# A change to a kernel

A Trainium2 kernel in Tile for eight cores. Each change is traced through the code before it is run; then its result is given, and at the end why.

## The inputs

From the reference program:

~~~python
kernel_name = 'mk_flamingo_gated_d1_seqx_r4_a84ed0'
~~~

The reference program's inputs, by name, type and shape, before any split over the cores:

~~~text
x: bfloat16 [1, 2048, 256]
ctx_768: bfloat16 [1, 1601, 192]
g_xattn: bfloat16 [1]
g_ffn: bfloat16 [1]
L0_xattn_Wq: bfloat16 [256, 256]
L0_xattn_bq: bfloat16 [256]
L0_xattn_Wk: bfloat16 [192, 256]
L0_xattn_bk: bfloat16 [256]
L0_xattn_Wv: bfloat16 [192, 256]
L0_xattn_bv: bfloat16 [256]
L0_xattn_W1: bfloat16 [256, 512]
L0_xattn_b1: bfloat16 [512]
L0_xattn_W2: bfloat16 [512, 256]
L0_xattn_b2: bfloat16 [256]
L0_ffn_Wg: bfloat16 [256, 16]
L0_ffn_bg: bfloat16 [16]
L0_ffn_w1: bfloat16 [16, 256, 256]
L0_ffn_b1: bfloat16 [16, 1]
L0_ffn_w2: bfloat16 [16, 256, 256]
L0_ffn_b2: bfloat16 [16, 1]
L0_ffn_w3: bfloat16 [16, 256, 256]
L0_ffn_b3: bfloat16 [16, 1]
~~~

## The kernel

This version passes the check below. Parts that the changes do not touch are left out, as marked.

~~~python
import concourse.tile as tile
from concourse import bass
from concourse import mybir
from concourse.libnrt import PhysicalAddress, get_dma_mask_from_physical, logical_to_physical_core_id
from concourse.kernels.custom_comms.mesh import tile_mesh_allgather_device
F32 = mybir.dt.float32
BF16 = mybir.dt.bfloat16
I32 = mybir.dt.int32
ALU = mybir.AluOpType
ACT = mybir.ActivationFunctionType
AX = mybir.AxisListType
GROUPS = [list(range(8))]
NTOK = 256
NKEY = 1601
KT = 13
NH = 16
NE = 16
CAP = 64
R = 24
C = 32
EPS = 1e-5
CHUNKS = ((0, 2), (2, 5))
LEAN = (0, 1, 2, 3, 4, 5, 33, 34, 37)
LIM2 = 240.0 ** 2
class CountingPE:
    def __init__(self, pe):
        self.pe, self.cols = pe, 0.0
    def matmul(self, out, lhsT, rhs, **kw):
        n = 1
        for d in rhs.shape[1:]:
            n *= d
        self.cols += n * lhsT.shape[0] / 128
        return self.pe.matmul(out, lhsT=lhsT, rhs=rhs, **kw)
    def transpose(self, out, in_, ident):
        self.cols += in_.shape[0] * in_.shape[0] / 128
        return self.pe.transpose(out, in_, ident)
def input_shard_spec():
    return {"x": (None, ("core_a", "core_b", "hbm"), None)}
def robust(tc, nc, ins, out, P, Q):
    V, S, G, T = nc.vector, nc.scalar, nc.gpsimd, nc.tensor
    C = 64
    with (
        tc.sbuf_pool(name="r_const", bufs=1) as cp,
        tc.sbuf_pool(name="r_work", bufs=1) as wp,
        tc.sbuf_pool(name="r_rot", bufs=3) as rp,
        tc.psum_pool(name="r_ps", bufs=2) as pp,
    ):
        x_sb = wp.tile([128, 2, 256], BF16, name="r_x_sb")
        nc.sync.dma_start(out=x_sb[:], in_=ins["x"][0].rearrange("(t p) d -> p t d", p=128))
        ctx_sb = wp.tile([128, KT, 192], BF16, name="r_ctx_sb")
        ctx = ins["ctx_768"][0]
        nc.scalar.dma_start(out=ctx_sb[:, 0:4, :], in_=ctx[0:512].rearrange("(k p) d -> p k d", p=128))
        wk_a = wp.tile([128, 256], BF16, name="r_wk_a")
        wk_b = wp.tile([64, 256], BF16, name="r_wk_b")
        wv_a = wp.tile([128, 256], BF16, name="r_wv_a")
        wv_b = wp.tile([65, 256], BF16, name="r_wv_b")
        wq = wp.tile([128, 2, 256], BF16, name="r_wq")
        nc.sync.dma_start(out=wk_a[:], in_=ins[P + "Wk"][0:128])
        nc.sync.dma_start(out=wk_b[:], in_=ins[P + "Wk"][128:192])
        nc.scalar.dma_start(out=wq[:], in_=ins[P + "Wq"].rearrange("(k p) d -> p k d", p=128))
        nc.sync.dma_start(out=ctx_sb[:, 4:12, :], in_=ctx[512:1536].rearrange("(k p) d -> p k d", p=128))
        nc.sync.dma_start(out=ctx_sb[0:65, 12, :], in_=ctx[1536:1601])
        nc.sync.dma_start(out=wv_a[:], in_=ins[P + "Wv"][0:128])
        nc.sync.dma_start(out=wv_b[0:64], in_=ins[P + "Wv"][128:192])
        nc.sync.dma_start(out=wv_b[64:65], in_=ins[P + "bv"].unsqueeze(0))
        bq_b = wp.tile([128, 2], BF16, name="r_bq_b")
        nc.sync.dma_start(out=bq_b[:], in_=ins[P + "bq"].rearrange("(k p) -> p k", p=128))
        gx_b = wp.tile([128, 2], BF16, name="r_gx_b")
        nc.sync.dma_start(out=gx_b[:, 0:1], in_=ins["g_xattn"].partition_broadcast(128))
        nc.sync.dma_start(out=gx_b[:, 1:2], in_=ins["g_ffn"].partition_broadcast(128))
        w1p = wp.tile([128, 4, 512], BF16, name="r_w1p")
        G.memset(w1p[:], 0.0)
        w1v = ins[P + "W1"].rearrange("(g h d) o -> h d g o", h=4, d=16)
        for h in range(4):
            nc.sync.dma_start(out=w1p[32 * h : 32 * h + 16], in_=w1v[h])
        b1c_b = wp.tile([128, 4], BF16, name="r_b1c_b")
        nc.sync.dma_start(out=b1c_b[:], in_=ins[P + "b1"].rearrange("(k p) -> p k", p=128))
        w2f = wp.tile([128, 4, 256], BF16, name="r_w2f")
        nc.sync.dma_start(out=w2f[:], in_=ins[P + "W2"].rearrange("(k p) d -> p k d", p=128))
        b2r = wp.tile([1, 256], BF16, name="r_b2r")
        nc.sync.dma_start(out=b2r[:], in_=ins[P + "b2"].unsqueeze(0))
        wg_b = wp.tile([128, 2, 16], BF16, name="r_wg_b")
        nc.sync.dma_start(out=wg_b[:], in_=ins[Q + "Wg"].rearrange("(k p) e -> p k e", p=128))
        bg_b = wp.tile([128, 1], BF16, name="r_bg_b")
        bgv = ins[Q + "bg"].unsqueeze(1)
        for s in range(8):
            nc.sync.dma_start(out=bg_b[16 * s : 16 * s + 16], in_=bgv)
        eb = wp.tile([1, 2, 16], BF16, name="r_eb")
        nc.sync.dma_start(out=eb[:, 0, :], in_=ins[Q + "b1"].rearrange("e o -> o e"))
        nc.sync.dma_start(out=eb[:, 1, :], in_=ins[Q + "b2"].rearrange("e o -> o e"))
        eb3 = wp.tile([128, 8], BF16, name="r_eb3")
        b3v = ins[Q + "b3"].rearrange("(i two) o -> two (i o)", two=2)
        for s in range(2):
            nc.sync.dma_start(out=eb3[64 * s : 64 * s + 64], in_=b3v[s].partition_broadcast(64))
        we = []
        for n in ("w1", "w2", "w3"):
            w = wp.tile([128, NE, 2, 256], BF16, name="r_e" + n)
            for h in range(2):
                nc.sync.dma_start(
                    out=w[:, 8 * h : 8 * h + 8],
                    in_=ins[Q + n][8 * h : 8 * h + 8].rearrange("e (k p) o -> p e k o", p=128),
                )
            we.append(w)
        idf = cp.tile([128, 128], F32, name="r_idf")
        G.memset(idf[:], 0.0)
        G.affine_select(out=idf[:], in_=idf[:], compare_op=ALU.not_equal, fill=1.0, base=0,
# ... lines 107 to 112 left out
        V.tensor_scalar(out=par_i[:, 1:2], in0=pi[:], scalar1=4, scalar2=1,
                        op0=ALU.logical_shift_right, op1=ALU.bitwise_and)
        par = cp.tile([128, 2], F32, name="r_par")
        V.tensor_copy(par[:, 1:2], par_i[:, 1:2])
        V.tensor_scalar(out=par[:, 0:1], in0=par[:, 1:2], scalar1=-1.0, scalar2=1.0, op0=ALU.mult, op1=ALU.add)
# ... lines 118 to 123 left out
        G.affine_select(out=smask[:], in_=smask[:], compare_op=ALU.is_ge, fill=0.0, base=0,
                        pattern=[[-16, 8], [0, 8]], channel_multiplier=1)
        G.affine_select(out=smask[:], in_=smask[:], compare_op=ALU.is_ge, fill=0.0, base=15,
                        pattern=[[16, 8], [0, 8]], channel_multiplier=-1)
        e16 = cp.tile([128, 16], F32, name="r_e16")
        V.tensor_reduce(out=e16[:], in_=idf[:].rearrange("p (s e) -> p e s", e=16), axis=AX.X, op=ALU.add)
# ... lines 130 to 316 left out
        V.tensor_scalar(out=lg[:], in0=lp[:], scalar1=bgc[:], scalar2=None, op0=ALU.add)
# ... lines 318 to 327 left out
        V.tensor_scalar(out=nmx[:], in0=send[:, 0:1], scalar1=-1.0, scalar2=None, op0=ALU.mult)
# ... lines 329 to 331 left out
        recv = wp.tile([128, 8, 72], F32, name="r_recv")
        tile_mesh_allgather_device(tc, recv[:], send[:], "R p f -> S p R f", replica_groups=GROUPS)
        gm = wp.tile([128, 1], F32, name="r_gm")
        V.tensor_reduce(out=gm[:], in_=recv[:, :, 0], axis=AX.X, op=ALU.max)
        ngm = wp.tile([128, 1], F32, name="r_ngm")
        V.tensor_scalar(out=ngm[:], in0=gm[:], scalar1=-1.0, scalar2=None, op0=ALU.mult)
        w8 = wp.tile([128, 8], F32, name="r_w8")
        S.activation(w8[:], recv[:, :, 0], ACT.Exp, bias=ngm[:])
        V.tensor_tensor(out=w8[:], in0=w8[:], in1=recv[:, :, 64], op=ALU.mult)
        den = wp.tile([128, 1], F32, name="r_den")
        V.tensor_reduce(out=den[:], in_=w8[:], axis=AX.X, op=ALU.add)
# ... lines 343 to 345 left out
        V.tensor_scalar(out=pr[:], in0=pr[:], scalar1=den[:], scalar2=None, op0=ALU.mult)
        own3 = wp.tile([128, 8, 8], F32, name="r_own3")
        V.tensor_tensor(out=own3[:], in0=send[:, 0:64].rearrange("p (s j) -> p s j", j=8), in1=smask[:], op=ALU.mult)
        own = wp.tile([128, 8], F32, name="r_own")
        V.tensor_reduce(out=own[:], in_=own3[:].rearrange("p s j -> p j s"), axis=AX.X, op=ALU.add)
        cnt = wp.tile([128, 8], F32, name="r_cnt")
        for j in range(8):
            cj = rp.tile([128, 8, 64], F32, name="r_cj")
            V.tensor_scalar(out=cj[:], in0=recv[:, :, 0:64], scalar1=own[:, j : j + 1], scalar2=0.0,
# ... lines 355 to 357 left out
        V.tensor_scalar(out=selc[:], in0=cnt[:], scalar1=float(CAP), scalar2=0.0, op0=ALU.is_lt, op1=ALU.add,
                        accum_out=sel1[:])
# ... lines 360 to 364 left out
        V.tensor_scalar(out=nm1[:], in0=np_[:, 0:1], scalar1=-1.0, scalar2=None, op0=ALU.add)
        oh = wp.tile([128, 64], F32, name="r_oh")
        thr = wp.tile([128, 1], F32, name="r_thr")
        V.tensor_scalar(out=oh[:], in0=iot[:], scalar1=nm1[:], scalar2=None, op0=ALU.is_equal)
        V.tensor_tensor(out=oh[:], in0=oh[:], in1=send[:, 0:64], op=ALU.mult)
        V.tensor_reduce(out=thr[:], in_=oh[:], axis=AX.X, op=ALU.add)
        has = wp.tile([128, 1], F32, name="r_has")
        V.tensor_scalar(out=has[:], in0=nm1[:], scalar1=0.0, scalar2=None, op0=ALU.is_ge)
        msk = wp.tile([128, 256], F32, name="r_msk")
        V.tensor_scalar(out=msk[:], in0=lg[:], scalar1=thr[:], scalar2=has[:], op0=ALU.is_ge, op1=ALU.mult)
        cum = wp.tile([128, 256], F32, name="r_cum")
        V.tensor_tensor_scan(out=cum[:], data0=on256[:], data1=msk[:], initial=0.0, op0=ALU.mult, op1=ALU.add)
        slot = wp.tile([128, 256], F32, name="r_slot")
        V.tensor_tensor(out=slot[:], in0=cum[:], in1=msk[:], op=ALU.mult)
# ... lines 379 to 387 left out
        V.tensor_scalar(out=io1[:], in0=iot[:], scalar1=1.0, scalar2=None, op0=ALU.add)
# ... lines 389 to 392 left out
        xs = wp.tile([128, 2, 1024], BF16, name="r_xs")
        h1 = wp.tile([128, 2, 1024], BF16, name="r_h1")
# ... lines 395 to 404 left out
        V.tensor_scalar(out=vt[:], in0=vps[:, :, 0], scalar1=low[:, 0:1], scalar2=None, op0=ALU.mult)
        V.scalar_tensor_tensor(out=vs[:], in0=vps[:, :, 1], scalar=low[:, 1:2], in1=vt[:], op0=ALU.mult, op1=ALU.add)
        for c in range(2):
# ... lines 408 to 414 left out
            V.tensor_copy(xs[:, :, cs], gp[:])
            src = xs
            for l, dst in ((0, h1), (1, h2)):
# ... lines 418 to 470 left out
def fast(tc, nc, ins, out, P, Q, flag):
    V, S, G, T = nc.vector, nc.scalar, nc.gpsimd, CountingPE(nc.tensor)
# ... lines 473 to 479 left out
    ):
# ... lines 481 to 500 left out
        G.affine_select(out=idb[:], in_=idb[:], compare_op=ALU.not_equal, fill=1.0, base=0,
                        pattern=[[-1, 128]], channel_multiplier=1)
        pid = G.partition_id()
        ctx_own = wp.tile([128, 192], BF16, name="ctx_own")
        G.dma_start(out=ctx_own[:], in_=ctx[bass.ds(pid * 128 + 512, 128)])
# ... lines 506 to 547 left out
        G.affine_select(out=tri[:], in_=onb[:, 0:128], compare_op=ALU.is_ge, fill=0.0, base=0,
                        pattern=[[1, 128]], channel_multiplier=-1)
# ... lines 550 to 594 left out
        recv = wp.tile([128, 8, 28], F32, name="recv")
# ... lines 596 to 614 left out
        with tc.psum_pool(name="ps", bufs=2) as pp:
# ... lines 616 to 782 left out
            def scores(n, hf, us):
                sc = big([128, 2, 4, 128], F32, "sc")
                for h in range(2):
                    for i, u in enumerate(us):
# ... lines 787 to 791 left out
                        if n in LEAN:
# ... lines 793 to 1075 left out
            own = wp.tile([128, 3], F32, name="own")
            with tc.collective(replica_groups=GROUPS, shared_outs=[recv[:]], sems=1) as cc:
                cc.remote_dma_broadcast_einops(recv[:], send[:], remote_sem=cc.sems[0], repeat="R p f -> S p R f")
                V.tensor_tensor(out=own3[:], in0=send[:, 1:25].rearrange("p (j s) -> p j s", s=8),
                                in1=smask[:].unsqueeze(1).to_broadcast([128, 3, 8]), op=ALU.mult)
                V.tensor_reduce(out=own[:], in_=own3[:], axis=AX.X, op=ALU.add)
                t1.keep()
                t1.lnx()
                cc.wait_inc(cc.sems[0], 16, acquire=[recv[:]])
        with tc.psum_pool(name="px", bufs=8, reuse_waits="tile") as px:
# ... lines 1086 to 1099 left out
            den = wp.tile([16, 1], F32, name="den")
            lden = wp.tile([16, 1], F32, name="lden")
            cc_ = wp.tile([16, 1], F32, name="cc_")
            pa = wp.tile([128, 2, 16], F32, name="pa")
            prb = wp.tile([128, 2, 16], BF16, name="prb")
            xs = wp.tile([128, 2, 512], BF16, name="xs")
            h1 = wp.tile([128, 2, 512], BF16, name="h1")
            h2 = wp.tile([128, 2, 512], BF16, name="h2")
            ST = wp.tile([128, 4, 256], BF16, name="ST")
            yS = wp.tile([128, 4, 256], BF16, name="yS")
            vt = wp.tile([128, 4, 4], F32, name="vt")
            vs = wp.tile([128, 4], F32, name="vs")
            b3v = wp.tile([128, 4], F32, name="b3v")
            l24s = wp.tile([128, 8], F32, name="l24s")
            l24 = wp.tile([128, 1], F32, name="l24")
            cnt4 = wp.tile([128, 1], F32, name="cnt4")
            fl1 = wp.tile([128, 1], F32, name="fl1")
            flm = wp.tile([128, 2], F32, name="flm")
            flb = wp.tile([128, 1], BF16, name="flb")
            res = [wp.tile([128, 256], BF16, name=f"res{t}") for t in range(2)]
            lps = {}
            def bias(h):
                for m in range(2):
                    b = bank([128, 2, 256], F32, "lps")
                    T.matmul(b[:], lhsT=onb[:, 0:128], rhs=ebr[:, h].rearrange("p l e s -> p l (e s)"),
                             start=True, stop=False, skip_group_check=True)
                    lps[0, h, m], lps[1, 1 - h, m] = b[:, 0, :], b[:, 1, :]
            def onehot(h):
                for t in range(2):
                    V.tensor_tensor(out=Sb[:, t, 8 * h : 8 * h + 8], in0=io1[:].unsqueeze(1).to_broadcast([128, 8, C]),
                                    in1=rk[:, t, 8 * h : 8 * h + 8].unsqueeze(2).to_broadcast([128, 8, C]),
                                    op=ALU.is_equal)
            def gather(h):
                gp = []
                for d in range(2):
                    gp.append(bank([128, 256], F32, "gp"))
                    for t in range(2):
                        T.matmul(gp[d][:], lhsT=xb[:, t, d * 128 : d * 128 + 128],
                                 rhs=Sb[:, t, 8 * h : 8 * h + 8, :].rearrange("p e s -> p (e s)"),
                                 start=(t == 0), stop=(t == 1), skip_group_check=True)
                return gp
            def layer(l, h, src, dst):
                cs = slice(256 * h, 256 * h + 256)
                for m in range(2):
                    for e in range(8):
                        for k in range(2):
                            T.matmul(lps[l, h, m][:, C * e : C * e + C],
                                     lhsT=we[l][:, 8 * h + e, k, m * 128 : m * 128 + 128],
                                     rhs=src[:, k, 256 * h + C * e : 256 * h + C * e + C],
                                     start=False, stop=(k == 1), skip_group_check=True)
                    if m == 0:
                        S.activation(dst[:, m, cs], lps[l, h, m][:], ACT.Relu)
                    else:
                        V.tensor_scalar(out=dst[:, m, cs], in0=lps[l, h, m][:], scalar1=0.0, scalar2=None, op0=ALU.max)
            def back(h):
                stp = bank([128, 2, 256], BF16, "stp")
                for i in range(2):
                    for t in range(2):
                        I = 2 * h + i
                        T.transpose(stp[:, i, t * 128 : t * 128 + 128],
                                    Sb[:, t, 4 * I : 4 * I + 4, :].rearrange("p e s -> p (e s)"), idb[:])
                V.tensor_copy(ST[:, 2 * h : 2 * h + 2, :], stp[:])
            def last(h):
                for i in range(2):
                    y3 = bank([128, 256], F32, "y3")
                    I = 2 * h + i
                    for k in range(2):
                        for e in range(4):
                            T.matmul(y3[32 * e : 32 * e + 32, :],
                                     lhsT=h2[:, k, 128 * I + C * e : 128 * I + C * e + C],
                                     rhs=we[2][:, 4 * I + e, k, :], start=(k == 0), stop=(k == 1),
                                     skip_group_check=True)
                    if i == 0:
                        V.tensor_scalar(out=yS[:, I, :], in0=y3[:], scalar1=b3c[:, I : I + 1],
                                        scalar2=vs[:, I : I + 1], op0=ALU.add, op1=ALU.mult)
                    else:
                        S.activation(yS[:, I, :], y3[:], ACT.Identity, scale=vs[:, I : I + 1], bias=b3v[:, I : I + 1])
            bias(0)
            bias(1)
            wmx = bank([128, 512], F32, "wmx")
            warm(wmx, 768)
            for j in range(3):
                cj = rp.tile([128, 8, 24], F32, name="cj")
                V.tensor_scalar(out=cj[:], in0=recv[:, :, 1:25], scalar1=own[:, j : j + 1], scalar2=0.0,
                                op0=ALU.is_gt, op1=ALU.add, accum_out=cnt[:, j : j + 1])
            V.tensor_scalar(out=selc[:], in0=cnt[:], scalar1=float(CAP), scalar2=0.0, op0=ALU.is_lt, op1=ALU.add,
                            accum_out=selb[:])
            np_ = bank([16, 1], F32, "np_")
            T.matmul(np_[:], lhsT=esum[:], rhs=selb[:], start=True, stop=True)
            warm(wmx, 512)
            V.tensor_reduce(out=gm[:], in_=recv[0:16, :, 1], axis=AX.X, op=ALU.max)
            V.tensor_scalar(out=ngm[:], in0=gm[:], scalar1=-1.0, scalar2=None, op0=ALU.mult)
            S.activation(w8[:], recv[0:16, :, 1], ACT.Exp, bias=ngm[:])
            V.scalar_tensor_tensor(out=oh[:], in0=iot[0:16], scalar=np_[:, 0:1], in1=send[0:16, 0:25],
                                   op0=ALU.is_equal, op1=ALU.mult, accum_out=thr[:])
            tb = bank([128, 16], F32, "tb")
            T.transpose(tb[:], thr[:].to_broadcast([16, 128]), idf[0:16, 0:16])
            warm(wmx, 512)
            V.tensor_tensor(out=mk[:], in0=lgt, in1=tb[:].unsqueeze(1).to_broadcast([128, 2, 16]), op=ALU.is_ge)
            rkp = bank([128, 2, 16], F32, "rkp")
            T.matmul(rkp[:], lhsT=tri[:], rhs=mk[:], start=True, stop=False, skip_group_check=True)
            T.matmul(rkp[:, 1, :], lhsT=onb[:, 0:128], rhs=mk[:, 0, :], start=False, stop=True, skip_group_check=True)
            warm(wmx, 512)
            V.tensor_tensor(out=w8j[:], in0=w8[:], in1=recv[0:16, :, 25], op=ALU.mult)
            V.tensor_reduce(out=den[:], in_=w8j[:], axis=AX.X, op=ALU.add)
            S.activation(lden[:], den[:], ACT.Ln)
            V.tensor_tensor(out=rk[:], in0=rkp[:], in1=mk[:], op=ALU.mult)
            onehot(0)
            onehot(1)
            gp = gather(0)
            S.copy(xs[:, 0, 0:256], gp[0][:])
            V.tensor_copy(xs[:, 1, 0:256], gp[1][:])
            V.tensor_tensor(out=cc_[:], in0=ngm[:], in1=lden[:], op=ALU.subtract)
            gp = gather(1)
            S.copy(xs[:, 0, 256:512], gp[0][:])
            V.tensor_copy(xs[:, 1, 256:512], gp[1][:])
            cb = bank([128, 16], F32, "cb")
            T.transpose(cb[:], cc_[:].to_broadcast([16, 128]), idf[0:16, 0:16])
            layer(0, 0, xs, h1)
            V.tensor_tensor(out=pa[:], in0=lgt, in1=cb[:].unsqueeze(1).to_broadcast([128, 2, 16]), op=ALU.add)
            S.activation(prb[:], pa[:], ACT.Exp)
            back(0)
            V.tensor_tensor(out=l24s[:], in0=recv[:, :, 24], in1=smask[:], op=ALU.mult)
            V.tensor_reduce(out=l24[:], in_=l24s[:], axis=AX.X, op=ALU.add)
            layer(0, 1, xs, h1)
            vps = bank([128, 4, 4], F32, "vps")
            for i in range(4):
                for t in range(2):
                    T.matmul(vps[:, i, :], lhsT=Sb[:, t, 4 * i : 4 * i + 4, :].rearrange("p e s -> p (e s)"),
                             rhs=prb[:, t, 4 * i : 4 * i + 4], start=(t == 0), stop=(t == 1), skip_group_check=True)
            V.tensor_tensor(out=vt[:], in0=vps[:], in1=vm[:].unsqueeze(1).to_broadcast([128, 4, 4]), op=ALU.mult)
            V.tensor_reduce(out=vs[:], in_=vt[:], axis=AX.X, op=ALU.add)
            V.tensor_tensor(out=b3v[:], in0=vs[:], in1=b3c[:], op=ALU.mult)
            layer(1, 0, h1, h2)
            back(1)
            cj = rp.tile([128, 8, 24], F32, name="cj")
            V.tensor_scalar(out=cj[:], in0=recv[:, :, 1:25], scalar1=l24[:], scalar2=0.0,
                            op0=ALU.is_gt, op1=ALU.add, accum_out=cnt4[:])
            V.tensor_reduce(out=flm[:], in_=recv[:, :, 26:28].rearrange("p r i -> p i r"), axis=AX.X, op=ALU.max)
            V.tensor_scalar(out=fl1[:], in0=flm[:, 0:1], scalar1=flm[:, 1:2], scalar2=LIM2, op0=ALU.mult, op1=ALU.is_le)
            V.tensor_scalar(out=fl1[:], in0=fl1[:], scalar1=-1.0, scalar2=1.0, op0=ALU.mult, op1=ALU.add)
            layer(1, 1, h1, h2)
            V.scalar_tensor_tensor(out=flb[:], in0=cnt4[:], scalar=float(CAP), in1=fl1[:], op0=ALU.is_lt, op1=ALU.add)
            last(0)
            flp = bank([1, 1], F32, "flp")
            T.matmul(flp[:], lhsT=flb[:], rhs=onb[:, 0:1], start=True, stop=True)
            last(1)
            for t in range(2):
                op = bank([128, 256], F32, "op")
                for i in range(4):
                    T.matmul(op[:], lhsT=ST[:, i, t * 128 : t * 128 + 128], rhs=yS[:, i, :],
                             start=(i == 0), stop=(i == 3), skip_group_check=True)
                V.scalar_tensor_tensor(out=res[t][:], in0=op[:], scalar=tg[:, 1:2], in1=x1[:, t, :],
                                       op0=ALU.mult, op1=ALU.add)
            ov = out[0].rearrange("(r t p) d -> p r t d", r=8, p=128)
            for t in range(2):
                nc.sync.dma_start(out=ov[:, 0, t, :], in_=res[t][:])
            V.tensor_scalar(out=flag[:], in0=flp[:], scalar1=0.0, scalar2=None, op0=ALU.is_gt)
            with tc.collective(replica_groups=GROUPS, shared_outs=[e[:] for e in every], sems=2) as cc:
                for arm in tc.SwitchCoreId([mybir.EngineType.Pool]):
                    r = arm.logical % 8
                    phys = [logical_to_physical_core_id(arm.logical - r + i, arm.node_id_4, trn_type="TRN2") for i in range(8)]
                    masks = [get_dma_mask_from_physical(p, phys[0]) for p in phys]
                    to = PhysicalAddress.from_phys(phys[0], node_id=arm.node_id_4)
                    if r == 0:
                        cc.wait_entry_barrier(synchronizes=[e[:] for e in every])
                        for t in range(2):
                            cc.wait_inc(cc.sems[t], sum(bin(m).count("1") for m in masks[1:]), acquire=[every[t][:]])
                    else:
                        for t in range(2):
                            cc.remote_dma(every[t][:, r - 1, :], res[t][:], remote_sem=cc.sems[t], pid=to.pnc,
                                          routing_id=to.rid, dma_engine_mask=masks[r])
            for t in range(2):
                nc.sync.dma_start(out=ov[:, 1:8, t, :], in_=every[t][:])
~~~

## The check

Each version is built for the chip and then run in the instruction-level simulator with its race detector on. The run must end, and the outputs must be finite and agree with the reference within bounds. A version can fail by a data race, a semaphore race, a deadlock, NaN or inf, wrong values, a read of memory that it has not written, or a refusal by the build. The simulator fills memory that was never written with NaN and refuses most reads of bytes that still belong to an earlier tile. Tile gives a tile its slot at its first write; tiles of one tag take their slots in the order in which the code first writes them, while other ready work may be reordered; a deadlock over slots is found when the kernel is built. The race detector takes semaphore waits and drains, with what follows from them, as order. Queue order serves between TensorE's matmuls and transposes, except in the row-tile case below; on another engine it does not order a compute instruction's write after an earlier compute instruction's read, whatever the distance. It also counts as data races, when nothing orders them, two engines on one PSUM bank and 32-partition quadrant, reads included; two matmuls from different row tiles of one tiling mode into one bank and quadrant; and two Pool instructions in which different Q7 cores both read or both write the same 16 partitions, the cores being counted from each operand's start partition. A wait on an engine's compute instruction covers its earlier compute instructions. Most reads of SBUF or PSUM bytes last written under another tensor's name are refused, padding included.

## Change 1, to the kernel above

~~~diff
--- before.py
+++ after.py
@@ -1180,7 +1180,7 @@
             warm(wmx, 768)
             for j in range(3):
                 cj = rp.tile([128, 8, 24], F32, name="cj")
-                V.tensor_scalar(out=cj[:], in0=recv[:, :, 1:25], scalar1=own[:, j : j + 1], scalar2=0.0,
+                (G if j == 0 else V).tensor_scalar(out=cj[:], in0=recv[:, :, 1:25], scalar1=own[:, j : j + 1], scalar2=0.0,
                                 op0=ALU.is_gt, op1=ALU.add, accum_out=cnt[:, j : j + 1])
             V.tensor_scalar(out=selc[:], in0=cnt[:], scalar1=float(CAP), scalar2=0.0, op0=ALU.is_lt, op1=ALU.add,
                             accum_out=selb[:])
~~~

### Trace

1. The diff has one hunk, in the loop `for j in range(3)` of `fast`. The call `V.tensor_scalar(... accum_out=cnt[:, j : j + 1])` becomes `(G if j == 0 else V).tensor_scalar(...)`. It touches `cj` (tag `cj`, pool `rp`), `recv[:, :, 1:25]`, `own[:, 0:1]` and `cnt[:, 0:1]`. No shape, index, tag, PSUM bank or hand-written semaphore changes.

2. The loop by hand:
   - j=0 runs on Pool: in0 `[128, 8, 24]`, scalar1 `own[:, 0:1]`, scalar2 0.0, ops is_gt then add, main output `cj` `[128, 8, 24]`, accumulator output `cnt[:, 0:1]`.
   - j=1 runs on Vector with `own[:, 1:2]` and `cnt[:, 1:2]`.
   - j=2 runs on Vector with `own[:, 2:3]` and `cnt[:, 2:3]`.

   Each trip should count, per partition, how many of 192 received candidates exceed the own value. The next line, `V.tensor_scalar(out=selc[:], in0=cnt[:], ...)`, compares all three columns with `float(CAP)` = 64.

3. Does Pool meet an operand in PSUM? `recv = wp.tile([128, 8, 28], F32, name="recv")` and `own = wp.tile([128, 3], F32, name="own")` come from `wp`, and `cj` comes from `rp`. The allocation of `cnt` and the opening of these pools are left out. `wp` also takes DMA destinations such as `ctx_own`, which DMA could not write in PSUM, so `recv` and `own` are in SBUF. On the printed lines no operand is shown in PSUM; this closes as far as they go.

4. Are the bytes of `recv` and `own` ready for Pool? `own` is written by `V.tensor_reduce(out=own[:], ...)`, which adds a Vector-to-Pool edge on a tile that Tile tracks. `recv` is obtained by `cc.wait_inc(cc.sems[0], 16, acquire=[recv[:]])`, which declares it as acquired, and the later read carries a dependency on that. The consumer on Vector reads `cnt[:]` and gets a Pool-to-Vector edge in place of the former same-engine one. Tile makes these semaphores itself, so neither a race nor an unwritten read follows.

5. Can slots of `cj` deadlock? The printed `rp.tile(..., name="cj")` is taken three times here and once more before `cnt4`. Each `cj` is written and read by nobody afterwards, so its release waits only for its own writer. The opening of `rp` in `fast` is left out, but with any depth the Pool write completes without waiting on a later `cj`. No cycle arises.

6. Do neighbouring Pool instructions conflict between Q7 cores? All operands of the moved instruction start at partition 0 and span 128, so core k serves 16k to 16k+15 of each. No cross-core read appears in the printed lines. Contention with Vector over the shared SBUF ports costs time only. This closes.

7. Is the instruction legal on Pool? The plain elementwise part would be a two-operation tensor-scalar with a pointer scalar, which is an ordinary one-input Pool loop. The accumulator output is different. The Trainium skill, in Advanced Engine Details and Errata, lists a "Per-partition accumulator variable (for fused tensor-scalar + reduce)" among the Vector engine's own features, and none among those of GpSimd. Its Vector page describes an op with an accumulator output as two instructions, the main one and an accumulator read, with that state living in the Vector datapath. The GpSimd page gives Pool elementwise loops, memset, copy, iota and cross-partition reduction, and no accumulator flop that such a read could drain.

8. Could the accumulator output be dropped silently instead of refused? Then `cnt[:, 0:1]` would stay unwritten, and `in0=cnt[:]` would read NaN or be refused as an unwritten read. A software accumulate on Pool would instead give exact integer counts up to 192, and the values would match. The skill does not state which of these holds. In the printed lines every `accum_out` is on `V`, while the `G` calls are memsets, affine selects, DMAs and `partition_id`. That is not proof, but it offers no support for the form on Pool.

9. Weighing: ordering, slots and memory spaces close on the printed lines. One operand is unsupported by anything documented: `accum_out` on a Pool tensor-scalar, a fused reduction tied to the Vector accumulator. A fault there would be met at instruction construction or verification, before any simulation. The forecast is a refusal by the build. The remaining doubt is that Pool software may implement the accumulate, in which case the counts agree and the version passes.

Verdict before the run: the build refuses it (chance of passing: 27 in 100).

### Result

The version was refused by the build.

~~~text
AssertionError: tensor_scalar on nc.gpsimd: accum_out (TensorScalarCacheReduce) is a Vector-engine-only form (neuron-cc: NCC_IBIR766); use nc.vector.tensor_scalar
~~~

## Trying a fix

Step 7 found it, and step 9 weighed it: the refused `tensor_scalar on nc.gpsimd` is trip j=0, whose `accum_out` is `cnt[:, 0:1]`. The repair keeps the comparison on Pool and sums `cj` on Vector. Trips 1 and 2 keep the legal form.

~~~diff
--- before.py
+++ after.py
@@ -1181,6 +1181,11 @@
             for j in range(3):
                 cj = rp.tile([128, 8, 24], F32, name="cj")
-                (G if j == 0 else V).tensor_scalar(out=cj[:], in0=recv[:, :, 1:25], scalar1=own[:, j : j + 1], scalar2=0.0,
-                                op0=ALU.is_gt, op1=ALU.add, accum_out=cnt[:, j : j + 1])
+                if j == 0:
+                    G.tensor_scalar(out=cj[:], in0=recv[:, :, 1:25], scalar1=own[:, j : j + 1], scalar2=None,
+                                    op0=ALU.is_gt)
+                    V.tensor_reduce(out=cnt[:, j : j + 1], in_=cj[:].rearrange("p r c -> p (r c)"), axis=AX.X, op=ALU.add)
+                else:
+                    V.tensor_scalar(out=cj[:], in0=recv[:, :, 1:25], scalar1=own[:, j : j + 1], scalar2=0.0,
+                                    op0=ALU.is_gt, op1=ALU.add, accum_out=cnt[:, j : j + 1])
             V.tensor_scalar(out=selc[:], in0=cnt[:], scalar1=float(CAP), scalar2=0.0, op0=ALU.is_lt, op1=ALU.add,
                             accum_out=selb[:])
~~~

Pool now writes only the 192 flags per partition, and Vector adds them into `cnt[:, 0:1]`, exact in fp32. Tile orders the read after the write, and the slot of `cj` is released after the sum. The new risks are a refusal of `is_gt` with a pointer scalar on Pool, and Pool now waiting for `recv` before its later work. Its own broadcast comes earlier in the code, so a deadlock is unlikely and a pass is expected. Chance of passing: 85 in 100.

The patched version passed the check.

The pass confirms that Pool accepts `is_gt` with the scalar `own[:, j : j + 1]` once the accumulator output is gone, and that the values agree; the patched version was not run on a chip. The patch cures the fault and keeps the comparison of trip 0 on Pool. It gives up the fused count: the sum returns to Vector as an added `V.tensor_reduce`. The printed lines show no other accumulator output on `G`.

## Why change 1 failed

The deciding rule comes from the message: a tensor-scalar with an accumulator output is a separate, fused form that only the Vector engine has. The builder asserts this while the instruction is being created, before slots or dependencies matter. Before the change all three trips ran on `V`, which has the form; that choice of engine alone protected these lines.

On a chip. The build refuses this version, so no program exists and nothing reaches a chip.

The trace in hindsight. Step 7 decided it by singling out the accumulator output as tied to the Vector engine, and step 9 placed the refusal at instruction construction or verification. Step 7 was an inference from what is listed for each engine, not from a stated ban. Step 8 left open whether Pool would drop the accumulation or do it in software; the builder's refusal makes both moot. Steps 3 and 5 rested partly on left-out lines, namely the allocation of `cnt` and the opening of `rp`. The failing version never reached the simulator, so its run tested nothing of steps 4 to 6. The patched version passed with the comparison on Pool, which agrees with their findings on ordering, slots and cores, although there `cj` also has a reader on Vector.

To carry over. When a `tensor_scalar` is moved from the Vector engine to Pool, check whether it carries `accum_out`: that makes it a fused reduce which the builder accepts on the Vector engine only, even where the plain form and its operands are legal.
